# A change to a kernel

A Trainium2 kernel in raw Bass for eight cores. Each change is traced through the code before it is run; then its result is given, and at the end why.

## The inputs

From the reference program:

~~~python
kernel_name = 'mk_decoder_preln_d1_seqx_r2_6950f6'
~~~

The reference program's inputs, by name, type and shape, before any split over the cores:

~~~text
x: float32 [16, 100, 512]
ctx_1024: float32 [16, 722, 512]
L0_attn_qkv_w: float32 [1536, 512]
L0_attn_qkv_b: float32 [1536]
L0_attn_out_w: float32 [512, 512]
L0_attn_out_b: float32 [512]
L0_attn_decay_alpha: float32 [16]
L0_xattn_W_qkv: float32 [512, 1536]
L0_xattn_W_proj: float32 [512, 512]
L0_xattn_b_proj: float32 [512]
L0_ffn_router_w: float32 [16, 512]
L0_ffn_router_b: float32 [16]
L0_ffn_expert_w: float32 [16, 512, 512]
~~~

## The kernel

This version passes the check below. Parts that the changes do not touch are left out, as marked.

~~~python
from contextlib import ExitStack
import concourse.bass as bass
from concourse import mybir
F32 = mybir.dt.float32
F16 = mybir.dt.float16
ALU = mybir.AluOpType
ACT = mybir.ActivationFunctionType
AX = mybir.AxisListType
P = 128
NCORES = 8
B, T, D = 16, 100, 512
LB = B // NCORES
NTK = LB * T
S = 722
H, HD = 16, 32
E = 16
KD = D // P
HB = P // HD
NC = -(-S // P)
CS = [min(P, S - c * P) for c in range(NC)]
SH = S // 2
VW = 2 * HD + 1
NU = LB * KD
NSTEP = NU * NC
SROWS = 3 * HD
PADQ = P - T
WS = 64.0
SCALE = float(HD) ** -0.5
LN_EPS = 1e-5
EPS = 1e-10
BIG = 3.0e38
PR = 4
PV_LAG = PR - 1
NRAW = 4
ESLOTS = 7
BANKS = 8
WARM_UP = 20
IDLE_PRODUCTS = 3
PIECES = [("qkv", 0, KD), ("qkv", 1, KD), ("qkv", 2, KD), ("ctx0", 0, KD // 2), ("ctx0", 1, KD // 2), ("xqkv", 1, KD),
          ("xqkv", 2, KD), ("wo", 0, KD), ("xqkv", 0, KD), ("ctx1", 0, KD // 2), ("ctx1", 1, KD // 2), ("wp", 0, KD)]
PIECES += [("expert", e, KD) for e in range(E)]
CHUNKS = [(i, kd) for i, (_, _, n) in enumerate(PIECES) for kd in range(n)]
PIECE = {(name, k): i for i, (name, k, _) in enumerate(PIECES)}
def chunks_to(piece):
    return sum(n for _, _, n in PIECES[:piece + 1])
def chunks_of(piece):
    return range(chunks_to(piece) - PIECES[piece][2], chunks_to(piece))
NH = 7
STEPS = [(u, c) for u in range(NU) for c in range(NC)]
STD_AT, NORM_AT, TURN_AT, ROUTE_AT = (5, 2), (5, 3), (5, 4), (6, 0)
def after(step, n):
    return STEPS[STEPS.index(step) + n]
IDLE_AT = ((5, 1), (5, 2), (5, 3))
POINTS = [f"M{j}" for j in range(HB + 1)] + STEPS
DEALT = [
    ("M0", 2, [("K", 4, 0), ("K", 4, 1)]),
    ("M4", 1, [("K", 5, 0)]),
    ((0, 0), 2, [("K", 5, 1), ("V", 1, 0), ("K", 6, 0), ("K", 6, 1), ("K", 7, 0), ("K", 7, 1)]),
    ((2, 0), 3, [("V", 1, 1), ("V", 1, 2), ("V", 1, 3), ("V", 1, 4), ("V", 1, 5)]), ((4, 3), KD, [("X", 0)]),
    (TURN_AT, 1, [("T", 0)]), (ROUTE_AT, 1, [("R", 0)]), ((6, 1), 2, [("E", 0), ("E", 1), ("E", 2)]),
    ((7, 1), 1, [("G", 0), ("I", 0)]), ((7, 3), 2, [("E", 3)]),
]
FILL_AT = {}
for _point, _units in (
        ("F1", [("K", 0, 0), ("K", 0, 1)]), ("F2", [("K", 1, 0)]), ("F3", [("K", 1, 1)]), ("F4", [("V", 0, 0)]),
        ("F5", [("V", 0, 1)]), ("F6", [("V", 0, 2)]), ("F7", [("V", 0, 3)]), ("F8", [("V", 0, 4), ("K", 2, 0)]),
        ("F9", [("K", 2, 1)]), ("F10", [("K", 3, 0), ("K", 3, 1), ("V", 0, 5)])):
    FILL_AT[_point] = [(unit, 0, 1) for unit in _units]
for _first, _parts, _units in DEALT:
    _i = POINTS.index(_first)
    for _k, _unit in enumerate(_units):
        for _part in range(_parts):
            FILL_AT.setdefault(POINTS[_i + _k * _parts + _part], []).append((_unit, _part, _parts))
for _point, _units in (
        ("tail1", [("E", 4)]), ("tail2", [("X", 1)]), ("tail3", [("E", 5)]), ("tail4", [("T", 1), ("E", 6)]),
        ("tail5", [("R", 1)]), ("tail6", [("G", 1), ("I", 1)])):
    FILL_AT[_point] = [(unit, 0, 1) for unit in _units]
EVACUATE_AT = {}
for _point, _units in FILL_AT.items():
    for _unit, _part, _parts in _units:
        if _part == _parts - 1:
            _at = (POINTS + ["tail1"])[POINTS.index(_point) + 1] if _point in POINTS else _point
            EVACUATE_AT.setdefault(_at, []).append(_unit)
FILL = [unit for units in FILL_AT.values() for unit, part, _ in units if part == 0]
FILL_NO = {unit: i for i, unit in enumerate(FILL)}
TURNED = [u for u in FILL if u[0] in "KVT"]
LATER = [u for u in FILL if u[0] != "E"]
SPLIT_AT = {}
ON_POOL = {i for i, (piece, _) in enumerate(CHUNKS) if PIECES[piece][0].startswith("ctx")}
for _unit, _piece in enumerate([PIECE["wp", 0]] + [PIECE["expert", e] for e in range(NH)]):
    for _c, _chunk in zip((2, 3, 4, 5) if _unit == KD else (1, 3, 4, 5), chunks_of(_piece)):
        SPLIT_AT.setdefault((_unit, _c), []).append(_chunk)
HALF_BANKS = (2, 3, 4, 5, 6, 7, 2)
FULL = list(range(NH, E))
EBANKS = (0, 4, 6, 2)
def decoder_layer(nc, x_in, ctx_in, qkv_w, out_w, xqkv_w, xproj_w, router_w, expert_w, qk_bias, row_bias, decay,
                  ident_in, dist_in, ones_in, y_out):
    gate_dram = nc.dram_tensor("gate_scratch", [LB, E, T], F32, kind="Internal").ap()
    with ExitStack() as stack:
        base = -(-nc.sbuf_base // 64) * 64
        room = nc.sbuf_usable_end - base - 128
        stack.enter_context(nc.sbuf_tensor("slab", [P, room], mybir.dt.uint8))
        cursor = [base]
        def at(name, shape, dt):
            n = mybir.dt.size(dt)
            for s in shape[1:]:
                n *= s
            t = nc.alloc_sbuf_tensor_at(name, shape, dt, offset=cursor[0])
            cursor[0] += -(-n // 32) * 32
            assert cursor[0] <= base + room, (name, cursor[0] - base - room)
            return t
        def pair(name, shape):
            return at(name + "_hi", shape, F16), at(name + "_lo", shape, F16)
        def ring(name, n, shape, dt):
            return [at(f"{name}{i}", shape, dt) for i in range(n)]
        def sem(name):
            return stack.enter_context(nc.semaphore(name))
        ident = at("ident", [P, P], F32)
        rows = at("rows", [T, 3 * D + E], F32)
        vb_row, ob_row, pb_row = (rows[:, i * D:(i + 1) * D] for i in range(3))
        rb_row = rows[:, 3 * D:3 * D + E]
        decay_row = at("decay_row", [T, H], F32)
        qkb_col = at("qkb_col", [P, 2 * KD], F32)
        X = at("X", [T, LB, D], F32)
        xn = ring("xn", LB, [T, D], F32)
        x2e = xn
        nT_hi, nT_lo = pair("nT", [P, KD, NTK])
        attT_hi, attT_lo = pair("attT", [P, KD, NTK])
        qx_hi, qx_lo = pair("qx", [P, KD, NTK])
        router_raw = at("router_raw", [P, KD, E], F32)
        rT_hi, rT_lo = pair("rT", [P, KD, E])
        eps_col = at("eps_col", [P, 1], F32)
        stats, mv = at("stats", [T, LB, 6], F32), at("mv", [T, LB, 2], F32)
        log_var, rstd, shift = (at(n, [T, LB], F32) for n in ("log_var", "rstd", "shift"))
        softplus = at("softplus", [T, 3, H], F32)
        sm_max, sm_sum = ring("sm_max", LB, [T, H], F32), ring("sm_sum", LB, [T, H], F32)
        negm = at("negm", [T, LB * H], F32)
        att2 = ring("att2", 2, [T, HB, HD], F32)
        av_hi, av_lo = at("av_hi", [T, HB, HD], F32), at("av_lo", [T, HB, HD], F32)
        rden = at("rden", [T, HB], F32)
        lg, rep = (at(n, [T, LB, E + 2], F32) for n in ("lg", "rep"))
        top8 = at("top8", [T, LB, 8], F32)
        mask, ex, gate = (at(n, [T, LB, E], F32) for n in ("mask", "ex", "gate"))
        gsum = at("gsum", [T, LB, 8], F32)
        gateT = ring("gateT", LB, [E, T], F32)
        raw = ring("raw", NRAW, [P, KD * D], F32)
        wop_hi, wop_lo = pair("wop", [P, KD, D])
        ew = [None] * ESLOTS
        first = cursor[0]
        wqkv_hi, wqkv_lo = pair("wqkv", [P, 3, KD, D])
        end = cursor[0]
        cursor[0] = first
        ctx_hi, ctx_lo = [None] * LB, [None] * LB
        ctx_hi[1], ctx_lo[1] = pair("ctx1", [P, KD, S])
        gateB = at("gateB", [P, E, NTK], F32)
        assert cursor[0] <= end
        cursor[0] = first
        ew[5] = pair("ew5", [P, KD, D])
        plain = ring("plain", 2, [P, KD, T], F32)
        assert cursor[0] <= first + 2 * KD * S * 2
        cursor[0] = end
        wx, VA = [None] * 3, [None] * LB
        for i, old in enumerate(("wx0", "ctx0", "wx1", "VA0", "wx2")):
            first = cursor[0]
            ew[i] = pair(f"ew{i}", [P, KD, D])
            end = cursor[0]
            if old == "VA0":
                plain += [at(f"plain{k}", [P, KD, T], F32) for k in (2, 3)]
            cursor[0] = first
            if old == "ctx0":
                ctx_hi[0], ctx_lo[0] = pair("ctx0", [P, KD, S])
            elif old == "VA0":
                VA[0] = at("VA0", [P, NC, H, VW], F16)
            else:
                wx[int(old[2])] = pair(old, [P, KD, D])
            cursor[0] = max(cursor[0], end)
        first = cursor[0]
        k_hi, k_lo = pair("k", [P, 4, S])
        end = cursor[0]
        cursor[0] = first
        acc = at("acc", [P, KD, NTK], F32)
        tmp = ring("tmp", 2, [P, KD, NTK], F32)
        assert cursor[0] <= end
        cursor[0] = end
        first = cursor[0]
        VA[1] = at("VA1", [P, NC, H, VW], F16)
        keys_place = cursor[0]
        KS = ring("KS", 2, [SROWS + 1, HB, 2, S], F16)
        QS = at("QS", [SROWS + 1, HB, KD, NTK], F16)
        P32 = ring("P32", PR, [P, HB * T], F32)
        P_hi, P_lo = ring("P_hi", PR, [P, HB * T + PADQ], F16), ring("P_lo", PR, [P, HB * T + PADQ], F16)
        end = cursor[0]
        cursor[0] = keys_place
        ew[6] = pair("ew6", [P, KD, D])
        plain += [at(f"plain{k}", [P, KD, T], F32) for k in (4, 5)]
        assert cursor[0] <= keys_place + 2 * HB * S * 2
        cursor[0] = first
        kbd = at("kbd", [P, KD, LB, HB, T], F32)
        qT = at("qT", [P, KD, NTK], F32)
        probs = ring("probs", LB, [T, KD, HB * T], F32)
        pT = ring("pT", LB, [T, KD, HB * T], F32)
        decay_bias = at("decay_bias", [T, KD, HB * T], F32)
        V1 = ring("V1", LB, [T, D], F32)
        neg_dist = at("neg_dist", [T, T], F32)
        assert cursor[0] <= end
        cursor[0] = end
        psum = stack.enter_context(nc.psum_tensor("psum", [P, BANKS, 512], F32))
        x_ld, ident_ld, rows_ld, qkb_ld, dist_ld, router_ld = (
            sem(f"{n}_ld") for n in ("x", "ident", "rows", "qkb", "dist", "router"))
        decay_ld = sem("decay_ld")
        first_ld = sem("first_ld")
        raw_ld = [sem(f"raw_ld{i}") for i in range(NRAW)]
        split_hi, split_lo, split_lo_pool, router_split = (
            sem(n) for n in ("split_hi", "split_lo", "split_lo_pool", "router_split"))
        zeros_set, eps_set, kbd_set, pad_set = (sem(f"{n}_set") for n in ("zeros", "eps", "kbd", "pad"))
        sp_dve, sp_act, decay_set = sem("sp_dve"), sem("sp_act"), sem("decay_set")
        class Norm:
            def __init__(self, n):
                self.bn, self.var, self.log, self.rec, self.shift, self.xn, self.tr, self.hi, self.lo, self.bias = (
                    sem(f"ln{n}_{s}") for s in ("bn", "var", "log", "rec", "shift", "xn", "tr", "hi", "lo", "bias"))
        ln1, ln2, ln3 = Norm(1), Norm(2), Norm(3)
        ln1_xn1, k_ev, k_ev2 = sem("ln1_xn1"), sem("k_ev"), sem("k_ev2")
        qk_mm, qk_ev, v_mm, v_ev = sem("qk_mm"), sem("qk_ev"), sem("v_mm"), sem("v_ev")
        s1_mm, s1_t, s1_max, s1_exp, s1_rec, s1_nrm = (
            sem(f"s1_{n}") for n in ("mm", "t", "max", "exp", "rec", "nrm"))
        pT_tr, pT_ev, o1_mm, o1_hi, o1_lo = sem("pT_tr"), sem("pT_ev"), sem("o1_mm"), sem("o1_hi"), sem("o1_lo")
        out_mm, res1, q_mm, q_hi, q_lo = sem("out_mm"), sem("res1"), sem("q_mm"), sem("q_hi"), sem("q_lo")
        fill_mm, fill_hi, fill_free, plain_ev = sem("fill_mm"), sem("fill_hi"), sem("fill_free"), sem("plain_ev")
        ones_ld, qs_ld = sem("ones_ld"), sem("qs_ld")
        ks_ld = [sem(f"ks_ld{p}") for p in range(NU // 2)]
        max_mm, max_rd, max_tr, max_ev = sem("max_mm"), sem("max_rd"), sem("max_tr"), sem("max_ev")
        st_mm, p_exp, p_los, pv_mm = sem("st_mm"), sem("p_exp"), sem("p_los"), sem("pv_mm")
        nrm, att_rd, at_tr, at_hi, at_lo = sem("nrm"), sem("att_rd"), sem("at_tr"), sem("at_hi"), sem("at_lo")
        lg_set, top_dve, lg_exp, x2e_set = (sem(n) for n in ("lg_set", "top_dve", "lg_exp", "x2e_set"))
        gate_out, gate_ld = sem("gate_out"), [[sem(f"gate_ld{b}_{part}") for part in range(2)] for b in range(LB)]
        half_mm, half_mul, plain_mul = sem("half_mm"), sem("half_mul"), sem("plain_mul")
        e_mm, e_mul, e_add, y_st = sem("e_mm"), sem("e_mul"), sem("e_add"), sem("y_st")
        STACK_DMAS = 3
        TOP_STEPS = 16
        def need(eng, s, v):
            if v > 0:
                eng.wait_ge(s, v)
        def filled(eng, unit):
            if unit[0] == "E":
                eng.wait_ge(plain_ev, unit[1] + 1)
            else:
                eng.wait_ge(fill_free, LATER.index(unit) + 1)
        def is_split(eng, piece, kd=None):
            kd = PIECES[piece][2] - 1 if kd is None else kd
            chunks = range(chunks_to(piece - 1) + kd + 1)
            mine = [c for c in chunks if CHUNKS[c][0] == piece]
            if any(c in ON_POOL for c in mine):
                eng.wait_ge(split_lo_pool, sum(c in ON_POOL for c in chunks))
            if any(c not in ON_POOL for c in mine):
                eng.wait_ge(split_lo, sum(c not in ON_POOL for c in chunks))
        def expert_read(eng, e):
            if e < NH:
                eng.wait_ge(half_mm, e + 1)
            else:
                eng.wait_ge(e_mm, e - NH + 1)
        def add_no(e, b=None):
            return b * NH + e if e < NH else (LB - 1) * NH + e
        def normalisation(eng, st, b):
            if st is ln1 and b == 1:
                eng.wait_ge(ln1_xn1, 1)
            else:
                eng.wait_ge(st.xn, b + 1)
        def keys_stacked(eng):
            for p in (NU // 2 - 2, NU // 2 - 1):
                eng.wait_ge(ks_ld[p], 16 * STACK_DMAS)
        def raw_of(piece):
            n = PIECES[piece][2]
            w = S if n < KD else D
            return raw[piece % NRAW][:, 0:n * w].rearrange("p (k n) -> p k n", k=n)
        def split_of(piece):
            name, k, n = PIECES[piece]
            if name == "qkv":
                return wqkv_hi[:, k], wqkv_lo[:, k]
            if name == "xqkv":
                return wx[k][0][:], wx[k][1][:]
            if name == "expert":
                return ew[k % ESLOTS][0][:], ew[k % ESLOTS][1][:]
            if name in ("wo", "wp"):
                return wop_hi[:], wop_lo[:]
            b = int(name[-1])
            return ctx_hi[b][:, k * n:(k + 1) * n, :], ctx_lo[b][:, k * n:(k + 1) * n, :]
# ... lines 287 to 304 left out
        def first_of_engine(chunk):
            return not any((c in ON_POOL) == (chunk in ON_POOL) for c in chunks_of(CHUNKS[chunk][0]) if c < chunk)
        def weight_scale(piece):
            return 1.0 if PIECES[piece][0].startswith("ctx") else WS
        def split3(hi_a, lo_a, hi_b, lo_b):
            return ((hi_a, hi_b), (hi_a, lo_b), (lo_a, hi_b))
        def bank(i, n=P, cols=512):
            return psum[0:n, i, 0:cols]
        def blocks(i, n=P, k=KD, width=P):
            return psum[0:n, i, 0:k * width].rearrange("p (k w) -> p k w", w=width)
        def tokens(b):
            return slice(b * T, b * T + T)
        def fill_bank(unit):
            return FILL_NO[unit] % 2
        def score_bank(m, f2):
            return (4, 6, 2, 4)[m] + f2
        def turn_bank(m, f2):
            return (6, 2, 4, 6)[m] + f2
        ATTEND_BANK, OUT_BANK, LN2_BANK, Q_BANKS, WARM_UP_BANK = 2, 4, 6, (2, 3, 4, 5), 7
        def max_bank(h):
            return (2, 4, 6, 2)[h] if h < HB else 2
# ... lines 326 to 328 left out
            def load(piece):
                if piece >= NRAW:
                    is_split(sp, piece - NRAW)
                name, k, n = PIECES[piece]
                src = {"qkv": qkv_w, "xqkv": xqkv_w, "expert": expert_w, "wo": out_w, "wp": xproj_w,
                       "ctx0": ctx_in[0], "ctx1": ctx_in[1]}[name]
                src = src[k] if name in ("qkv", "xqkv", "expert") else src
                if name.startswith("ctx"):
                    src = src[:, k * n:(k + 1) * n, :]
                sp.dma_start(raw_of(piece), src).then_inc(raw_ld[piece % NRAW], 16)
# ... lines 339 to 352 left out
            def stack_queries():
                for r, part in enumerate((qx_hi, qx_lo, qx_hi)):
                    sp.dma_start(QS[HD * r:HD * r + HD, :, :, :], part[:]).then_inc(qs_ld, 16)
            def stack_keys(p):
                filled(sp, ("K", 2 * p + 1, 1))
                if p >= 2:
                    sp.wait_ge(st_mm, (2 * p - 2) * NC)
                two = slice(2 * p % 4, 2 * p % 4 + 2)
                for r, part in enumerate((k_hi, k_hi, k_lo)):
                    sp.dma_start(KS[p % 2][HD * r:HD * r + HD, :, :, :], part[:, two, :]).then_inc(ks_ld[p], 16)
# ... lines 363 to 372 left out
            def load_next():
                if nxt[0] < len(PIECES):
                    load(nxt[0])
                    nxt[0] += 1
            def send_gates(b):
                filled(sp, ("G", b))
                sp.dma_start(gate_dram[b], gateT[b][:]).then_inc(gate_out, 16)
                sp.wait_ge(gate_out, 16 * (b + 1))
                for part in range(2):
                    es = slice(part * NH, NH if part == 0 else E)
                    sp.dma_start(gateB[:, es, tokens(b)],
                                 gate_dram[b][es, :].partition_broadcast(P)).then_inc(gate_ld[b][part], 16)
# ... lines 385 to 409 left out
            def add_bias(st, b, bias):
                normalisation(pool, st, b)
                pool.tensor_tensor(X[:, b, :], X[:, b, :], bias, ALU.add).then_inc(st.bias, 1)
            def scale_probs(m):
                b, hf = m // 2, m % 2
                pool.wait_ge(s1_rec, m + 1)
                heads = slice(hf * H // 2, (hf + 1) * H // 2)
                pr = probs[b][:].rearrange("q f (j k) -> q (f j) k", j=HB)[:, heads, :]
                pool.tensor_tensor(pr, pr, sm_sum[b][:, heads].unsqueeze(2).to_broadcast([T, H // 2, T]),
                                   ALU.mult).then_inc(s1_nrm, 1)
            def split(chunk):
                piece, kd = CHUNKS[chunk]
                if chunk not in ON_POOL:
                    return
                if first_of_engine(chunk):
                    split_place_free(pool, piece)
                pool.wait_ge(split_hi, chunk + 1)
                hi, lo = split_of(piece)
                pool.tensor_tensor(lo[:, kd, :], raw_of(piece)[:, kd, :], hi[:, kd, :],
                                   ALU.subtract).then_inc(split_lo_pool, 1)
# ... lines 430 to 449 left out
            def add_parts(u):
                pool.wait_ge(nrm, 3 * u + 3)
                need(pool, at_tr, u - 1)
                pool.tensor_tensor(att2[u % 2][:], av_hi[:], av_lo[:], ALU.add).then_inc(att_rd, 1)
# ... lines 454 to 465 left out
            def add_expert(i, cols):
                need(pool, e_add, i)
                a = acc[:, :, cols]
                t = tmp[i % 2][:, :, 0:cols.stop - cols.start]
                pool.tensor_tensor(a, a, t, ALU.add).then_inc(e_add, 1)
# ... lines 471 to 489 left out
            def split(chunk):
                piece, kd = CHUNKS[chunk]
                if chunk == 0:
                    act.wait_ge(first_ld, 16)
                elif kd == 0 or chunk == KD // 2:
                    act.wait_ge(raw_ld[piece % NRAW], 16 * (piece // NRAW + 1))
                if kd == 0:
                    split_place_free(act, piece)
                last = act.activation(split_of(piece)[0][:, kd, :], raw_of(piece)[:, kd, :], ACT.Copy,
                                      scale=weight_scale(piece))
                last.then_inc(split_hi, 1)
            def split_piece(name, k=0):
                for chunk in chunks_of(PIECE[name, k]):
                    split(chunk)
            def inverse_std(st, b):
                act.wait_ge(st.var, b + 1)
                act.activation(log_var[:, b:b + 1], mv[:, b, 1:2], ACT.Ln, bias=eps_col[0:T, 0:1]).then_inc(st.log, 1)
                act.wait_ge(st.log, b + 1)
                act.activation(rstd[:, b:b + 1], log_var[:, b:b + 1], ACT.Exp, scale=-0.5).then_inc(st.rec, 1)
            def normalised(st, b):
                act.wait_ge(st.shift, b + 1)
                act.activation(xn[b][:], X[:, b, :], ACT.Identity, bias=shift[:, b:b + 1],
                               scale=rstd[:, b:b + 1]).then_inc(st.xn, 1)
            def turned_hi(st, b, bk):
                act.wait_ge(st.tr, b + 1)
                act.activation(nT_hi[:, :, tokens(b)], blocks(bk, width=T), ACT.Copy).then_inc(st.hi, 1)
# ... lines 516 to 531 left out
            def qk_out(i):
                act.wait_ge(qk_mm, i + 1)
                src = psum[:, 4 + i % 4, 0:NTK]
                if i < KD:
                    act.activation(qT[:, i, :], src, ACT.Identity, bias=qkb_col[:, i:i + 1],
                                   scale=1.0 / WS).then_inc(qk_ev, 1)
                    return
                for j in range(HB // 2):
                    r = slice(HD * j, HD * j + HD)
                    last = act.activation(kbd[r, i - KD, :, j, :], src[r, :].rearrange("p (b t) -> p b t", b=LB),
                                          ACT.Identity, bias=qkb_col[r, i:i + 1], scale=1.0 / WS)
                last.then_inc(k_ev, 1)
# ... lines 544 to 556 left out
            def exponentials(m):
                b, hf = m // 2, m % 2
                act.wait_ge(s1_max, m + 1)
                for h in range(hf * H // 2, (hf + 1) * H // 2):
                    pr = probs[b][:, h // HB, (h % HB) * T:(h % HB + 1) * T]
                    last = act.activation(pr, pr, ACT.Exp, bias=sm_max[b][:, h:h + 1], accum_out=sm_sum[b][:, h:h + 1])
                last.then_inc(s1_exp, 1)
            def turned_probs(m):
                b, hf = m // 2, m % 2
                for f2 in range(2):
                    act.wait_ge(pT_tr, 2 * m + f2 + 1)
                    act.activation(pT[b][:, 2 * hf + f2, :], bank(turn_bank(m, f2), T, HB * T),
                                   ACT.Copy).then_inc(pT_ev, 1)
            def attended_hi(b):
                act.wait_ge(o1_mm, b + 1)
                act.activation(attT_hi[:, :, tokens(b)], blocks(ATTEND_BANK + b, width=T), ACT.Copy).then_inc(o1_hi, 1)
# ... lines 573 to 633 left out
            def max_out(u):
                b, f = u // KD, u % KD
                act.wait_ge(max_tr, u + 1)
                act.activation(QS[SROWS:SROWS + 1, :, f, tokens(b)],
                               psum[SROWS:SROWS + 1, 2, 0:HB * T].rearrange("o (j t) -> o j t", j=HB),
                               ACT.Copy).then_inc(max_ev, 1)
            def attended_again_hi(u):
                b, f = u // KD, u % KD
                act.wait_ge(at_tr, u + 1)
                act.activation(attT_hi[:, f, tokens(b)], psum[:, 6 + u % 2, 300:300 + T], ACT.Copy).then_inc(at_hi, 1)
            def gate_exp(b):
                act.wait_ge(top_dve, b * TOP_STEPS + 2)
                act.activation(ex[:, b, :], ex[:, b, :], ACT.Exp).then_inc(lg_exp, 1)
# ... lines 647 to 680 left out
            def split(chunk):
                piece, kd = CHUNKS[chunk]
                if chunk in ON_POOL:
                    return
                if first_of_engine(chunk):
                    split_place_free(dve, piece)
                dve.wait_ge(split_hi, chunk + 1)
                hi, lo = split_of(piece)
                dve.scalar_tensor_tensor(out=lo[:, kd, :], in0=raw_of(piece)[:, kd, :], scalar=weight_scale(piece),
                                         in1=hi[:, kd, :], op0=ALU.mult, op1=ALU.subtract).then_inc(split_lo, 1)
            def split_piece(name, k=0):
                for chunk in chunks_of(PIECE[name, k]):
                    split(chunk)
            def statistics(st, b):
                dve.bn_stats(stats[:, b, :], X[:, b, :]).then_inc(st.bn, 1)
                dve.wait_ge(st.bn, b + 1)
                dve.bn_aggr(mv[:, b, :], stats[:, b, :]).then_inc(st.var, 1)
            def scale_shift(st, b):
                dve.wait_ge(st.rec, b + 1)
                dve.scalar_tensor_tensor(out=shift[:, b:b + 1], in0=mv[:, b, 0:1], scalar=-1.0, in1=rstd[:, b:b + 1],
                                         op0=ALU.mult, op1=ALU.mult).then_inc(st.shift, 1)
            def turned_lo(st, b, bk):
                dve.wait_ge(st.hi, b + 1)
                dve.scalar_tensor_tensor(out=nT_lo[:, :, tokens(b)], in0=blocks(bk, width=T), scalar=1.0,
                                         in1=nT_hi[:, :, tokens(b)], op0=ALU.mult, op1=ALU.subtract).then_inc(st.lo, 1)
# ... lines 706 to 731 left out
            def keys_out(i):
                dve.wait_ge(qk_mm, i + 1)
                for j in range(HB // 2, HB):
                    r = slice(HD * j, HD * j + HD)
                    last = dve.tensor_scalar(kbd[r, i - KD, :, j, :],
                                             psum[r, 4 + i % 4, 0:NTK].rearrange("p (b t) -> p b t", b=LB), 1.0 / WS,
                                             qkb_col[r, i:i + 1], ALU.mult, ALU.add)
                last.then_inc(k_ev2, 1)
            def v_out(b):
                dve.wait_ge(v_mm, b + 1)
                dve.scalar_tensor_tensor(out=V1[b][:], in0=bank(b, T), scalar=1.0 / WS, in1=vb_row, op0=ALU.mult,
                                         op1=ALU.add).then_inc(v_ev, 1)
            dve.wait_ge(rows_ld, 16)
            def half(hf):
                return slice(hf * H // 2, (hf + 1) * H // 2)
            def by_head(b):
                return probs[b][:].rearrange("q f (j k) -> q (f j) k", j=HB)
            def logits(m):
                b, hf = m // 2, m % 2
                dve.wait_ge(s1_mm, m + 1)
                f, bk = slice(2 * hf, 2 * hf + 2), score_bank(m, 0)
                dve.scalar_tensor_tensor(out=probs[b][:, f, :], in0=psum[0:T, bk:bk + 2, 0:HB * T], scalar=SCALE,
                                         in1=decay_bias[:, f, :], op0=ALU.mult, op1=ALU.add).then_inc(s1_t, 1)
                dve.wait_ge(s1_t, m + 1)
                dve.tensor_reduce(sm_max[b][:, half(hf)], by_head(b)[:, half(hf), :], AX.X, ALU.max,
                                  negate=True).then_inc(s1_max, 1)
            def invert_sums(m):
                b, hf = m // 2, m % 2
                dve.wait_ge(s1_exp, m + 1)
                dve.reciprocal(sm_sum[b][:, half(hf)], sm_sum[b][:, half(hf)]).then_inc(s1_rec, 1)
            def attended_lo(b):
                dve.wait_ge(o1_hi, b + 1)
                dve.scalar_tensor_tensor(out=attT_lo[:, :, tokens(b)], in0=blocks(ATTEND_BANK + b, width=T), scalar=1.0,
                                         in1=attT_hi[:, :, tokens(b)], op0=ALU.mult, op1=ALU.subtract).then_inc(o1_lo, 1)
            def residual(b, src, bias, done):
                dve.wait_ge(bias, b + 1)
                dve.scalar_tensor_tensor(out=X[:, b, :], in0=src, scalar=1.0 / WS, in1=X[:, b, :], op0=ALU.mult,
                                         op1=ALU.add).then_inc(done, 1)
                dve.wait_ge(done, b + 1)
# ... lines 771 to 877 left out
            def maximum(h):
                dve.wait_ge(max_mm, h + 1)
                bk = max_bank(h)
                dve.tensor_reduce(negm[:, h:h + 1], psum[0:T, bk:bk + 2, 0:SH], AX.XY, ALU.max,
                                  negate=True).then_inc(max_rd, 1)
            def normalise(u):
                pv = psum[0:T, 6 + u % 2, 0:HB * VW].rearrange("q (j w) -> q j w", w=VW)
                dve.wait_ge(pv_mm, (u + 1) * NC)
                need(dve, att_rd, u)
                dve.reciprocal(rden[:].unsqueeze(2), pv[:, :, HD:HD + 1]).then_inc(nrm, 1)
                dve.wait_ge(nrm, 3 * u + 1)
                scale = rden[:].unsqueeze(2).to_broadcast([T, HB, HD])
                dve.tensor_tensor(av_hi[:], pv[:, :, 0:HD], scale, ALU.mult).then_inc(nrm, 1)
                dve.tensor_tensor(av_lo[:], pv[:, :, HD + 1:VW], scale, ALU.mult).then_inc(nrm, 1)
            def attended_again_lo(u):
                b, f = u // KD, u % KD
                dve.wait_ge(at_hi, u + 1)
                dve.scalar_tensor_tensor(out=attT_lo[:, f, tokens(b)], in0=psum[:, 6 + u % 2, 300:300 + T], scalar=1.0,
                                         in1=attT_hi[:, f, tokens(b)], op0=ALU.mult, op1=ALU.subtract).then_inc(at_lo, 1)
            chained = [0]
            def chain(ins):
                chained[0] += 1
                ins.then_inc(top_dve, 1)
                dve.wait_ge(top_dve, chained[0])
            def share(b, i):
                return gsum[:, b, i:i + 1].to_broadcast([T, E])
            def largest_logits(b):
                lg_b = lg[:, b, 0:E]
                filled(dve, ("R", b))
                chain(dve.max(top8[:, b, :], lg[:, b, :]))
                chain(dve.tensor_tensor(ex[:, b, :], lg_b, top8[:, b, 2:3].to_broadcast([T, E]), ALU.subtract))
                chain(dve.match_replace(rep[:, b, :], top8[:, b, :], lg[:, b, :], -BIG))
                chain(dve.tensor_tensor(mask[:, b, :], rep[:, b, 0:E], lg_b, ALU.not_equal))
            def router_softmax(b):
                ex_b = ex[:, b, :]
                dve.wait_ge(lg_exp, b + 1)
                chain(dve.tensor_reduce(gsum[:, b, 0:1], ex_b, AX.X, ALU.add))
                chain(dve.reciprocal(gsum[:, b, 1:2], gsum[:, b, 0:1]))
                chain(dve.tensor_tensor(ex_b, ex_b, share(b, 1), ALU.mult))
                chain(dve.tensor_tensor(ex_b, ex_b, mask[:, b, :], ALU.mult))
                chain(dve.tensor_reduce(gsum[:, b, 2:3], ex_b, AX.X, ALU.add))
            def gates(b):
                ex_b = ex[:, b, :]
                chain(dve.tensor_scalar(gsum[:, b, 2:3], gsum[:, b, 2:3], EPS, None, ALU.add))
                chain(dve.reciprocal(gsum[:, b, 3:4], gsum[:, b, 2:3]))
                chain(dve.tensor_tensor(ex_b, ex_b, share(b, 3), ALU.mult))
                chain(dve.tensor_reduce(gsum[:, b, 4:5], ex_b, AX.X, ALU.add))
                chain(dve.tensor_scalar(gsum[:, b, 5:6], gsum[:, b, 4:5], EPS, WS, ALU.max, ALU.mult))
                chain(dve.reciprocal(gsum[:, b, 6:7], gsum[:, b, 5:6]))
                chain(dve.tensor_tensor(gate[:, b, :], ex_b, share(b, 6), ALU.mult))
            def residual_with_router(b):
                dve.tensor_scalar(gsum[:, b, 5:6], gsum[:, b, 4:5], EPS, None, ALU.mult).then_inc(x2e_set, 1)
                dve.wait_ge(x2e_set, 2 * b + 1)
                dve.tensor_scalar(x2e[b][:], X[:, b, :], gsum[:, b, 5:6], None, ALU.add).then_inc(x2e_set, 1)
# ... lines 932 to 997 left out
            def product(dst, stationary, moving, arrive=None, part=0, parts=1):
                n = 0
                for kd in range(KD):
                    if arrive is not None and n * parts // (3 * KD) == part:
                        arrive(kd)
                    for a, b in split3(*stationary(kd), *moving(kd)):
                        if n * parts // (3 * KD) == part:
                            mm = pe.matmul(dst, a, b, start=(n == 0), stop=(n == 3 * KD - 1), skip_group_check=parts > 1)
                        n += 1
                return mm
            def transposes(dst, src):
                for kd in range(KD):
                    last = pe.transpose(dst[:, kd, 0:T], src[0:T, kd * P:kd * P + P], ident[0:T, 0:T])
                return last
            def turn_tokens(st, b, bk):
                normalisation(pe, st, b)
                transposes(blocks(bk, width=T), xn[b]).then_inc(st.tr, 1)
            def arriving(name, k=0):
                return lambda kd: is_split(pe, PIECE[name, k], kd)
            def keep_warm(bk, operand, n):
                for _ in range(n):
                    pe.matmul(bank(bk, P, 2 * NTK), operand[:, 0, 0:P], operand[:, 0:2, :], start=True, stop=True)
# ... lines 1020 to 1031 left out
            def values(b):
                product(bank(b, T), lambda kd: (nT_hi[:, kd, tokens(b)], nT_lo[:, kd, tokens(b)]),
                        lambda kd: (wqkv_hi[:, 2, kd, :], wqkv_lo[:, 2, kd, :]),
                        arriving("qkv", 2) if b == 0 else None).then_inc(v_mm, 1)
            def scores(m):
                b, hf = m // 2, m % 2
                for f2 in range(2):
                    f = 2 * hf + f2
                    mm = pe.matmul(bank(score_bank(m, f2), T, HB * T), qT[:, f, tokens(b)],
                                   kbd[:, f, b, :, :].rearrange("p j t -> p (j t)"), start=True, stop=True)
                mm.then_inc(s1_mm, 1)
            def turn_probs(m):
                b, hf = m // 2, m % 2
                pe.wait_ge(s1_nrm, m + 1)
                pe.wait_ge(s1_t, min(m + 2, 4))
                need(pe, pT_ev, 2 if m == 3 else 0)
                for f2 in range(2):
                    for j in range(HB):
                        tr = pe.transpose(psum[0:T, turn_bank(m, f2), j * T:j * T + T],
                                          probs[b][:, 2 * hf + f2, j * T:j * T + T], ident[0:T, 0:T])
                    tr.then_inc(pT_tr, 1)
            def attend(b):
                pe.wait_ge(pT_ev, 4 * b + 4)
                pe.wait_ge(v_ev, b + 1)
                for f in range(KD):
                    for j in range(HB):
                        h = f * HB + j
                        mm = pe.matmul(psum[HD * j:HD * j + HD, ATTEND_BANK + b, f * T:f * T + T],
                                       V1[b][:, h * HD:h * HD + HD], pT[b][:, f, j * T:j * T + T], start=True, stop=True)
                mm.then_inc(o1_mm, 1)
            def project_out(b):
                pe.wait_ge(o1_lo, b + 1)
                pe.wait_ge(pT_ev, 6)
                product(bank(OUT_BANK + b, T), lambda kd: (attT_hi[:, kd, tokens(b)], attT_lo[:, kd, tokens(b)]),
                        lambda kd: (wop_hi[:, kd, :], wop_lo[:, kd, :]),
                        arriving("wo") if b == 0 else None).then_inc(out_mm, 1)
            def expert(e, dst, cols, half_done=None, part=0, parts=1):
                hi, lo = ew[e % ESLOTS]
                mm = None
                for nb in range(KD):
                    if nb * parts // KD != part:
                        continue
                    n = slice(nb * P, nb * P + P)
                    mm = product(dst(nb), lambda kd: (hi[:, kd, n], lo[:, kd, n]),
                                 lambda kd: (nT_hi[:, kd, cols], nT_lo[:, kd, cols]))
                    if half_done is not None and nb == KD // 2 - 1:
                        mm.then_inc(half_done, 1)
                return mm
# ... lines 1080 to 1168 left out
            def scores_for_max(h):
                u = h // HB
                b, f, j = u // KD, u % KD, h % HB
                if j == 0:
                    pe.wait_ge(ks_ld[u // 2], 16 * STACK_DMAS)
                need(pe, max_rd, h if h >= HB else h - HB + 2)
                need(pe, max_ev, u)
                for i in range(2):
                    mm = pe.matmul(bank(max_bank(h) + i, T, SH), QS[0:SROWS, j, f, tokens(b)],
                                   KS[u // 2 % 2][0:SROWS, j, u % 2, SH * i:SH * i + SH], start=True, stop=True)
                mm.then_inc(max_mm, 1)
            def turn_max(u):
                pe.wait_ge(max_rd, (u + 1) * HB)
                for j in range(HB):
                    mm = pe.matmul(psum[SROWS:SROWS + 1, 2, j * T:j * T + T], negm[:, u * HB + j:u * HB + j + 1],
                                   ident[0:T, 0:T], start=True, stop=True)
                mm.then_inc(max_tr, 1)
# ... lines 1186 to 1203 left out
            def turn_attended(u):
                pe.wait_ge(att_rd, u + 1)
                pe.transpose(psum[:, 6 + u % 2, 300:300 + T], att2[u % 2][:].rearrange("q j d -> q (j d)"),
                             ident[0:T, 0:T]).then_inc(at_tr, 1)
# ... lines 1208 to 1264 left out
def kernel(x, ctx_1024, L0_attn_qkv_w, L0_attn_qkv_b, L0_attn_out_w, L0_attn_out_b, L0_attn_decay_alpha,
# ... lines 1266 to 1269 left out
    def whole(a):
        return np.ascontiguousarray(np.asarray(a))
    def by_rows(w, parts=1):
        w = np.asarray(w).reshape(KD, P, parts, -1).transpose(2, 1, 0, 3)
        return whole(w if parts > 1 else w[0])
    def repeated(a, n):
        return np.broadcast_to(np.asarray(a), (n,) + np.asarray(a).shape)
    def heads_inside(w):
        return np.asarray(w).reshape(D, KD, HB, HD).transpose(0, 1, 3, 2).reshape(D, D)
# ... lines 1279 to 1300 left out
    a = {n: nc.dram_tensor(n, v.shape, mybir.dt.from_np(v.dtype), kind="ExternalInput").ap() for n, v in maps[0].items()}
    y = nc.dram_tensor("y", (P, KD, NTK), F32, kind="ExternalOutput").ap()
# ... lines 1303 to 1308 left out
~~~

## The check

Each version is built for the chip and then run in the instruction-level simulator with its race detector on. The run must end, and the outputs must be finite and agree with the reference within bounds. A version can fail by a data race, a semaphore race, a deadlock, NaN or inf, wrong values, a read of memory that it has not written, or a refusal by the build. The simulator fills memory that was never written with NaN and refuses most reads of bytes that still belong to an earlier tile.

## Change 1, to the kernel above

~~~diff
--- before.py
+++ after.py
@@ -55,8 +55,9 @@
 DEALT = [
     ("M0", 2, [("K", 4, 0), ("K", 4, 1)]),
     ("M4", 1, [("K", 5, 0)]),
-    ((0, 0), 2, [("K", 5, 1), ("V", 1, 0), ("K", 6, 0), ("K", 6, 1), ("K", 7, 0), ("K", 7, 1)]),
-    ((2, 0), 3, [("V", 1, 1), ("V", 1, 2), ("V", 1, 3), ("V", 1, 4), ("V", 1, 5)]), ((4, 3), KD, [("X", 0)]),
+    ((0, 0), 2, [("K", 5, 1)]), ((0, 2), 3, [("V", 1, 0)]), ((0, 5), 2, [("K", 6, 0)]), ((1, 1), 3, [("K", 6, 1)]),
+    ((1, 4), KD, [("V", 1, 1)]), ((2, 2), 3, [("K", 7, 0), ("K", 7, 1), ("V", 1, 2), ("V", 1, 3), ("V", 1, 4)]),
+    ((4, 5), 2, [("V", 1, 5)]), ((4, 3), KD, [("X", 0)]),
     (TURN_AT, 1, [("T", 0)]), (ROUTE_AT, 1, [("R", 0)]), ((6, 1), 2, [("E", 0), ("E", 1), ("E", 2)]),
     ((7, 1), 1, [("G", 0), ("I", 0)]), ((7, 3), 2, [("E", 3)]),
 ]
~~~

### Trace

1. There is one hunk, in `DEALT`. `("K", 5, 1)` stays at `(0, 0)` in 2 parts. `("V", 1, 0)` takes 3 parts from `(0, 2)`, K60 2 from `(0, 5)`, K61 3 from `(1, 1)`, V11 `KD` from `(1, 4)`. K70, K71, V12, V13 and V14 take 3 each from `(2, 2)`, V15 2 from `(4, 5)`. The X0 entry keeps `(4, 3)`, 4 parts. `FILL_AT`, `EVACUATE_AT`, `FILL_NO`, `LATER`, PSUM banks 0 and 1, and every count from `fill_mm`, `fill_hi`, `fill_free` derive from it. No shape or allocation moves.

2. Points. `NC = 6`, five M points, so `(u, c)` is point 5+6u+c. Before: K71 at 15-16, V14 at 26-28, V15 at 29-31, X0 at 32-35; no two units share a point. After: K51 5-6, V10 7-9, K60 10-11, K61 12-14, V11 15-18, K70 19-21, K71 22-24, V12 25-27, V13 28-30, V14 31-33, V15 34-35, X0 32-35. X0 now shares 32-33 with V14 and 34-35 with V15.

3. Can the overlap put two open accumulation groups in one bank? `FILL` follows the key order of `FILL_AT` and takes units at part 0: V14 at key 31, X0 at key 32, V15 at key 34. The F points give 14 units, then K40 is 14, K51 17, V10 18, V11 21, V13 25, V14 26, X0 27, V15 28, T0 29. With `FILL_NO[unit] % 2`, V14 and V15 sit in bank 0 and X0 in bank 1. The Trainium skill's PSUM page says a first matmul clears bits over its own bank only, so X0's partial sum is kept. No collision of groups.

4. Does V15 start on a free bank? V14 is evacuated at point 34, the point of V15's first part. Its `fill_free` count is 27. Whether the PE's wait can stall a cycle there depends on `fill` and `evacuate`, partly left out. Nothing printed shows a cycle.

5. Do V values arrive in time? `PV_LAG = 3`, so the product of step (4,5) is issued at (5,2), point 37; V15 is evacuated at 36. V14 is evacuated at 34 for a product at 36, V13 at 31 for 35. These close on schedule.

6. Do keys arrive? K71 is evacuated at point 25, `(3, 2)`. `stack_keys(3)` also has `sp.wait_ge(st_mm, (2 * p - 2) * NC)`, 24, met after (3,5), so that queue was already held longer. Closed.

7. Weight places. Expert 2 takes `wx1`, and its first split is at `(3, 1)`, point 24, where K71's last part reads `wx1`. Expert 4 takes `wx2` at `(5, 1)`, after V15's last part at (5,0). A wait on the matmul fits both; a wait on the evacuation at (3,2) from ACT at (3,1) would lock. `split_place_free` is partly left out, so this remains an exposure, not a finding.

8. Do evacuations follow the numbering? Key 35 holds `[(V15, 1, 2), (X0, 3, 4)]`, since the V15 entry precedes X0 in `DEALT`. So `EVACUATE_AT` at 36 is [V15, X0], while `LATER` is V14, X0, V15, T0. `filled` waits `LATER.index(unit) + 1`: 27 for V14, 28 for X0, 29 for V15. If increments follow the listed evacuation order, the 28th comes from V15 and the 29th from X0. A `filled` wait for X0 is then met by V15. Before, V15 was 28 and X0 29, in both orders.

9. Who is hurt? X0's evacuation is the residual write of `X[:, 0, :]`; no separate semaphore for a second residual is declared beside `res1`. `statistics` runs `dve.bn_stats(stats[:, b, :], X[:, b, :])` with no wait of its own on that write. A `filled` wait on X0 would let it through early. The Trainium skill's VectorE page says the DRAIN after every DVE op does not make a same-engine read-after-write safe; a wait or an explicit drain is needed. V15's own reader waits 29 and over-waits, harmlessly.

10. `fill_mm` counts: PE finishes V15 then X0 at point 35, 28 then 29. An evacuator of V15 asking 29 and X0 asking 28 would both be safe in the listed order. So the early pass concerns `fill_free`.

11. Weighing. The mismatch between `LATER` and evacuation order is read from printed lines; its consequence is an unordered read of `X` after the residual. Possible deadlock at (3,1) ranks second, since its wait is unseen. The forecast is a data race on `X`.

Verdict before the run: it fails with a data race (chance of passing: 27 in 100).

### Result

The version failed with a data race.

~~~text
RaceCondition: Single-core race (core 0)
READ(X_53) without proper synchronization with prior op WRITE(X_53) which is DVE instruction #172, but this READ is only synchronized with DVE instructions through #171.
Prior Instruction I-1500 : DVE TensorScalarPtr wait:S[ln2_bias]>=1 out=[dt.float32@X_53_set:[[1024, 100], [1, 512]]] in=[dt.float32@psum_set+512:[[4096, 100], [1, 512]], 0.015625, dt.float32@X_53_set:[[1024, 100], [1, 512]]] op0=AluOpType.mult reverse0=False op1=AluOpType.add reverse1=False apply_transpose=False is_tensor_scalar_addr=False is_scalar_tensor_tensor=True is_tensor_tensor_scan=False negate_second_output=False  update:S[fill_free]++1
Current Instruction I-1502 : DVE BNStats wait:S[fill_free]>=28 out=[dt.float32@stats_66_set:[[12, 100], [1, 6]]] in=[dt.float32@X_53_set:[[1024, 100], [1, 512]]]  update:S[ln3_bn]++1
~~~

## Trying a fix

Step 8 found this fault and step 9 its reader. In the message BNStats waits `fill_free` >= 28, while the write of `X`, DVE instruction #172, brings count 29. V15's evacuation brought 28. The entry for V15 stands before the one for X0 in `DEALT`; exchanging them gives both lists one order.

~~~diff
--- before.py
+++ after.py
@@ -58,5 +58,5 @@
     ((0, 0), 2, [("K", 5, 1)]), ((0, 2), 3, [("V", 1, 0)]), ((0, 5), 2, [("K", 6, 0)]), ((1, 1), 3, [("K", 6, 1)]),
     ((1, 4), KD, [("V", 1, 1)]), ((2, 2), 3, [("K", 7, 0), ("K", 7, 1), ("V", 1, 2), ("V", 1, 3), ("V", 1, 4)]),
-    ((4, 5), 2, [("V", 1, 5)]), ((4, 3), KD, [("X", 0)]),
+    ((4, 3), KD, [("X", 0)]), ((4, 5), 2, [("V", 1, 5)]),
     (TURN_AT, 1, [("T", 0)]), (ROUTE_AT, 1, [("R", 0)]), ((6, 1), 2, [("E", 0), ("E", 1), ("E", 2)]),
     ((7, 1), 1, [("G", 0), ("I", 0)]), ((7, 3), 2, [("E", 3)]),
~~~

Point 35 now ends X0, then V15, and `EVACUATE_AT` at 36 is [X0, V15]. `FILL` and `LATER` are unchanged, so the waits for 28 and 29 match the increments, and `fill_mm` counts come in number order too. Points, parts and banks stay. V15 is evacuated after the residual, still one point before its product at 37. A hidden fault in the left-out place waits for expert weights remains possible but less likely. Chance of passing: 85 in 100.

The patched version passed the check.

The pass bears out that V15 and X0 now raise `fill_free` in the order in which `LATER` numbers them; the patched version was not run on a chip. The patch cures the fault and keeps every point, part and bank of the change, the overlap of X0 with V14 and V15 included. It gives up only V15's place before X0 at points 34 to 36. The forecast's words on `fill_mm` and on the order inside a point rest on left-out lines, which the pass fits.

## Why change 1 failed

`filled` waits for `LATER.index(unit) + 1`, so the k-th increment of `fill_free` has to come from the k-th unit of `LATER`. `LATER` follows `FILL`, which orders units by their first part, while `EVACUATE_AT` lists them by their last. Before the change no two units of `DEALT` shared a point, so both orders agreed. After it X0 starts at point 32 and V15 at 34, and both end at 35, where the order of their entries in `DEALT` decides which is listed first.

The Trainium skill's VectorE page measured a following scalar operand and a tail read, not a full-tile `bn_stats`; damage on a chip was not tested.

The trace in hindsight. Steps 8 and 9 decided it. The increment order in step 8 was conditional, because the body of `evacuate` is not printed; the message supports it.

Steps 4, 7 and 10 also leaned on left-out lines. The patched version keeps K71 at points 22 to 24 and V15 at 34 and 35, so its pass settles the deadlock doubts of steps 4 and 7 for the simulator, at (3,1) and at (5,1) alike.

To carry over. When a schedule change lets units overlap and one counting semaphore numbers them by first part, check that increments still come in that order, especially where two units finish at the same point.
